# A change to a kernel

A Trainium2 kernel in raw Bass. Each change is traced through the code before it is run; then its result is given, and at the end why.

## The inputs

From the reference program:

~~~python
kernel_name = 'mk_seq_preln_d1_jaxref_r4_e8a406'
~~~

The reference program's inputs, by name, type and shape:

~~~text
L0_attn_residual: float32 [2, 2048, 256]
L0_attn_W_key: float32 [16, 256, 64]
L0_attn_W_query: float32 [16, 256, 64]
L0_attn_W_values: float32 [16, 256, 64]
L0_attn_W_output: float32 [16, 64, 256]
L0_attn_Bias_key: float32 [16, 64]
L0_attn_Bias_query: float32 [16, 64]
L0_attn_Bias_values: float32 [16, 64]
L0_attn_Bias_output: float32 [256]
L0_ffn_qweights: int32 [6, 256, 256]
L0_ffn_scales: float32 [6, 256, 16]
L0_ffn_biases: float32 [6, 256]
L0_ffn_lora_a: float32 [6, 32, 256]
L0_ffn_lora_b: float32 [6, 256, 32]
L0_ffn_ln_gamma: float32 [3, 256]
L0_ffn_ln_beta: float32 [3, 256]
~~~

## The kernel

This version passes the check below. Parts that the changes do not touch are left out, as marked.

~~~python
from contextlib import ExitStack
import numpy as np
import concourse.bass as bass
from concourse import mybir
F32 = mybir.dt.float32
F32R = mybir.dt.float32r
BF16 = mybir.dt.bfloat16
I32 = mybir.dt.int32
ALU = mybir.AluOpType
ACT = mybir.ActivationFunctionType
AX = mybir.AxisListType
P = 128
CH = 512
# ... lines 14 to 16 left out
NEVER = -1e30
LN_EPS = 1e-5
START = 1
# ... lines 20 to 40 left out
GROUPS = [3, 2, 1, 0]
TILES = [(g, tile) for g in GROUPS for tile in tiles_of(g)]
NT = len(TILES)
FIRST_TILE = {g: min(t for t in range(NT) if TILES[t][0] == g) for g in GROUPS}
FIRST_USE = {c: min(t for t in range(NT) if TILES[t][1][0][0] // 4 == c) for c in GROUPS}
LAST_TILE = {g: max(t for t in range(NT) if TILES[t][0] == g) for g in GROUPS}
# ... lines 47 to 60 left out
NPROJ = 12
PROJ_CHUNKS = [3, 2, 1, 0]
# ... lines 63 to 66 left out
HEAD = [slice(64 * h, 64 * h + 64) for h in range(2)]
# ... lines 68 to 75 left out
NUMS = 3
# ... lines 77 to 90 left out
NHALF = HALVES_TO[NT]
def half_index(i, t, h, half):
# ... lines 93 to 102 stand in the diff
    order = []
    for kind, n in FIRST_ORDER:
        if kind in ("proj", "max"):
# ... lines 106 to 125 left out
        kind = {"vt": "fin", "mt": "fin"}.get(use[0], use[0])
# ... lines 127 to 130 left out
    return first, users
# ... lines 132 to 138 stand in the diff
    qweights, w_scales, lora_a, lora_b = ffn_weights
    n_layers = qweights.shape[0]
    R = lora_a.shape[1]
    n_pairs = w_qkv[0].shape[0] // 2
    N = n_b * n_pairs
    S = 4 * CH
    with ExitStack() as ctx:
        def sb(name, shape, dt=F32):
            return ctx.enter_context(nc.sbuf_tensor(name, shape, dt))
        sems = []
        def sem(name):
            sems.append(ctx.enter_context(nc.semaphore(name)))
# ... lines 151 to 172 stand in the diff
        minus_half = sb("minus_half", [P, 4])
        stats = sb("stats", [P, 2, 4, 6])
        mv = sb("mv", [P, 2, 4, 2])
# ... lines 176 to 179 left out
        q_hi = sb("q_hi", [P, 2, S], F32R)
# ... lines 181 to 214 stand in the diff
        place, users = background(N, n_pairs)
        zeroed = sem("zeroed")
        shaped = sem("shaped")
        set_up = sem("set_up")
        consts = sem("consts")
        counted = sem("counted")
        w_loaded = sem("w_loaded")
        xs_loaded = [sem(f"xs_loaded{c}") for c in range(4)]
        gate_zeroed = sem("gate_zeroed")
        stats_done = sem("stats_done")
# ... lines 225 to 228 left out
        shift_done = sem("shift_done")
# ... lines 230 to 235 stand in the diff
        lora_turned = sem("lora_turned")
# ... lines 237 to 239 left out
        proj_done = sem("proj_done")
# ... lines 241 to 248 left out
        fin_read = sem("fin_read")
        den_read = sem("den_read")
        masked_row_in = sem("masked_row_in")
        s_ready = sem("s_ready")
        p_ready = sem("p_ready")
        pv_done = sem("pv_done")
        added = sem("added")
        added_last = sem("added_last")
        sums_ready = sem("sums_ready")
# ... lines 258 to 266 stand in the diff
        masked_num_ready = sem("masked_num_ready")
# ... lines 268 to 271 left out
        num_ready = sem("num_ready")
        o_ready = sem("o_ready")
        o_stored = [sem(f"o_stored{b}") for b in range(NUMS)]
        def cols(c):
            return slice(CH * c, CH * (c + 1))
# ... lines 277 to 280 left out
        def bank(kind, j, n, h=0):
            return ps_bg[:, (place[kind, j, n] + h) % BANKS, :]
        def reads(kind, j, c):
            return users[place[kind, j, c]][1]
        def nth(i, group):
            return 4 * i + 3 - group
        def ln_count(batch, c):
            return 4 * batch + PROJ_CHUNKS.index(c) + 1
# ... lines 289 to 294 stand in the diff
        with nc.Block() as block:
            @block.sync
# ... lines 297 to 302 stand in the diff
                            sp.dma_start(w_in[:, s, m, :].rearrange("p (n h) -> p n h", n=2),
                                         w_qkv[m].rearrange("(a n) (s p) h -> a s p n h", n=2, p=P)[pair, s]
                                         ).then_inc(w_loaded, 16)
                        sp.dma_start(bias[:, m:m + 1],
# ... lines 307 to 316 stand in the diff
                    for b, of in enumerate((slice(0, 4), slice(4, n_layers))):
# ... lines 318 to 345 stand in the diff
                                     "a (p e) -> p a e", e=16)).then_inc(e_sq_in, 16)
                def spread_masked(i, c):
                    if nth(i, c) >= 2:
                        sp.wait_ge(masked_num_ready, START + nth(i, c) - 1)
# ... lines 350 to 376 left out
                def store_heads(i, c):
                    sp.wait_ge(o_ready, START + nth(i, c) + 1)
                    sp.dma_start(ot[i // n_pairs, i % n_pairs, 3 - c], num[:, nth(i, c) % NUMS]
                                 ).then_inc(o_stored[nth(i, c) % NUMS], 16)
                load_x(0, 3)
# ... lines 382 to 437 stand in the diff
                    if more:
# ... lines 439 to 450 stand in the diff
                put_inverse(N - 1, 0)
# ... lines 452 to 456 left out
            def _(pool):
# ... lines 458 to 467 left out
                    g.tensor_tensor(shift[:, n % 2], minus_mean[:, n % 2], rstd[:, n % 2], ALU.mult).then_inc(shift_done, 1)
# ... lines 469 to 481 stand in the diff
                pool.wait_ge(counted, START + 1)
# ... lines 483 to 486 left out
                g.iota(keys_after[:, :, :, :], pattern=[[-CH, 4], [0, 2], [-1, 16]], base=S - 1,
                       channel_multiplier=-16, allow_small_or_imprecise_dtypes=True).then_inc(after_ready, 1)
                pool.wait_ge(shaped, START + 6)
# ... lines 490 to 497 stand in the diff
                for h in range(2):
                    g.memset(max_gate[64 * h:64 * h + 1, :].bitcast(F32), 1.0).then_inc(consts, 1)
# ... lines 500 to 506 left out
                def masked_part(i, group):
# ... lines 508 to 515 stand in the diff
                    pool.wait_ge(scale_in[group % 2], START + 32 * (2 * i + (3 - group) // 2 + 1))
                    pool.wait_ge(num_ready, START + n + 1)
                    g.tensor_tensor(num[:, n % NUMS, :], num[:, n % NUMS, :], scale[:, group % 2, :], ALU.mult
                                    ).then_inc(o_ready, 1)
                for i in range(N - 1):
                    n = 0
                    for t in range(LAST_TILE[1] + 1):
                        group, tile = TILES[t]
                        for c in (3, 2, 1):
                            if t == MASKED_TILE[c]:
# ... lines 526 to 531 stand in the diff
# ... lines 532 to 566 left out
            def _(pe):
                def bank_read(kind, j, n, h=0):
                    k = place[kind, j, n] + h
                    if k >= BANKS:
                        reader, count = users[k - BANKS]
                        pe.wait_ge({"proj": proj_read, "max": max_read, "fin": fin_read, "den": den_read, "ln": xs_ready,
# ... lines 573 to 586 stand in the diff
                    pe.wait_ge(xn_done, START + n)
                    for s in range(halves):
                        if batch:
                            bank_read("ln", batch, c, s)
                            to = bank("ln", batch, c, s)
# ... lines 592 to 605 stand in the diff
                                       start=(h == 0), stop=True, skip_group_check=True)
                    mm.then_inc(lora_turned, 1)
                def turn_weight(l):
# ... lines 609 to 611 left out
                    for s in range(halves):
                        for h in range(halves):
                            at = s * D + h * P
# ... lines 615 to 620 stand in the diff
                    mm.then_inc(w_summed, 1)
# ... lines 622 to 658 left out
                def scores_wait(i, t):
# ... lines 660 to 662 left out
                    if t == 0:
                        pe.wait_ge(proj_read, START + NPROJ * (i + 1))
                def scores(i, t, n):
# ... lines 666 to 671 stand in the diff
# ... lines 672 to 680 left out
                    for h in range(2):
                        pe.matmul(out[h], k_hi[HEAD[h], i % 2, keys], q_lo[HEAD[h], i % 2, q], start=False, stop=False,
                                  skip_group_check=True)
# ... lines 684 to 694 stand in the diff
                        for h in range(2):
                            last[h].then_inc(s_ready, 1)
# ... lines 697 to 774 left out
            def _(act):
# ... lines 776 to 786 left out
                def evacuate(j, kind, c, written):
                    act.wait_ge(fin_written, START + written)
                    if kind == "vt":
# ... lines 790 to 826 stand in the diff
                        act.wait_ge(w_summed, START + l - 1)
# ... lines 828 to 839 stand in the diff
                for k, (kind, c) in enumerate(FIN_FIRST[:-1]):
                    evacuate(0, kind, c, k + 1)
                def exponentials(i, t, n):
                    tile = TILES[t][1]
                    half = tile[n][3] // CH
# ... lines 845 to 866 left out
                for i in range(N):
                    for n in range(SLOTS):
# ... lines 869 to 876 left out
# ... lines 877 to 882 stand in the diff
                            if next_batch(i) is not None and TURN_AT[c] == n:
                                take_x(next_batch(i), c)
# ... lines 885 to 890 left out
            def _(dve):
                e = nc.vector
                def low(j, u):
# ... lines 894 to 896 left out
                        e.tensor_scalar(vt[:, cols(c)], bank("proj", j, u), bias[:, 2:3], None,
                                        ALU.add).then_inc(proj_read, 1)
# ... lines 899 to 901 left out
# ... lines 902 to 907 stand in the diff
                    for h in range(2):
                        of = bank("max", j, n, h)[:, 0:w]
# ... lines 910 to 923 left out
                def scan(j, c):
                    if c < 3:
# ... lines 926 to 941 stand in the diff
# ... lines 942 to 944 left out
                def invert(i, group):
# ... lines 946 to 948 left out
# ... lines 949 to 955 stand in the diff
                    e.tensor_tensor(by_group, by_group,
                                    sc_in[:, halves * l:halves * l + halves, :].rearrange("p h k -> p (h k)").unsqueeze(2)
                                    .to_broadcast([P, halves * D // 16, 16]), ALU.mult).then_inc(w_dequant, 1)
                def add_last(t):
# ... lines 960 to 972 left out
                    for kb, q0, w, at in tile:
                        for h in range(2):
# ... lines 975 to 978 left out
# ... lines 979 to 991 stand in the diff
# ... lines 992 to 994 left out
                def tile_stats(batch, c, t):
                    n = ln_count(batch, c)
                    b = n % 2
                    if t == 0:
# ... lines 999 to 1005 stand in the diff
                    dve.wait_ge(stats_done, START + 4 * n)
# ... lines 1007 to 1010 left out
                    e.tensor_scalar(var_eps[:, b], mv[:, b, :, 1], LN_EPS, None, ALU.add).then_inc(var_done, 1)
                def standardise(c):
                    n = ln_count(0, c)
# ... lines 1014 to 1020 stand in the diff
                    row_stats(0, c)
# ... lines 1022 to 1028 stand in the diff
                    elif what == "proj":
# ... lines 1030 to 1034 left out
                for i in range(N):
                    for n in range(SLOTS + 1):
# ... lines 1037 to 1055 left out
                        for c in PROJ_CHUNKS:
                            if next_batch(i) is not None and STATS_AT[c] <= n < STATS_AT[c] + 4:
# ... lines 1058 to 1063 stand in the diff
                            if n == INVERT_SLOT[g]:
# ... lines 1065 to 1074 left out
def feed_forward(nc, x, ot, home, w_out, b_out, biases, gamma, beta, out):
    n_chunks = x.shape[0]
    D = w_out.shape[1]
    halves = D // P
    n_pairs = w_out.shape[0] // P
    n_blk = gamma.shape[0]
    n_rounds = n_chunks // 2
    with ExitStack() as ctx:
        def sb(name, shape, dt=F32):
            return ctx.enter_context(nc.sbuf_tensor(name, shape, dt))
        sems = []
        def sem(name):
            sems.append(ctx.enter_context(nc.semaphore(name)))
            return sems[-1]
# ... lines 1089 to 1098 left out
        x_in = [sb(f"c_x_in{b}", [P, 4, D]) for b in range(2)]
# ... lines 1100 to 1104 left out
        stats = [sb(f"c_stats{L}", [P, 4, 6]) for L in range(LANES)]
        mv = [sb(f"c_mv{L}", [P, 4, 2]) for L in range(LANES)]
        var_eps = [sb(f"c_var{L}", [P, 4]) for L in range(LANES)]
        rstd = [sb(f"c_rstd{L}", [P, 4]) for L in range(LANES)]
        ps = [ctx.enter_context(nc.psum_tensor(f"c_ps{L}", [P, 2, CH], F32)) for L in range(LANES)]
        ps_y = [ps[L][:, :, :].rearrange("p b (t d) -> p (b t) d", d=D) for L in range(LANES)]
        wait_here = sb("c_wait_here", [P, 1])
        zeroed = sem("c_zeroed")
        ident_ready = sem("c_ident_ready")
        piece_loaded = [[sem(f"c_piece_loaded{g}_{p}") for p in range(PIECES)] for g in range(2)]
        w_loaded = sem("c_w_loaded")
# ... lines 1116 to 1121 left out
        stats_done = [sem(f"c_stats_done{L}") for L in range(LANES)]
# ... lines 1123 to 1415 left out
def program(nc, residual, w_key, w_query, w_values, w_output, b_key, b_query, b_values, b_output,
            qweights, scales, biases, lora_a, lora_b, ln_gamma, ln_beta, out):
    B, S, D = residual.shape
    n_heads, _, H = w_key.shape
    n_chunks = B * S // CH
    halves = D // P
    n_pairs = n_heads // 2
    ot = nc.dram_tensor("heads_turned", [B, n_pairs, 4, P, CH], F32).ap()
    x = residual.rearrange("b (c t p) d -> (b c) p t d", c=S // CH, p=P)
    y = out.rearrange("b (c t p) d -> (b c) p t d", c=S // CH, p=P)
# ... lines 1426 to 1435 stand in the diff
        "L0_ffn_qweights", "L0_ffn_scales", "L0_ffn_biases", "L0_ffn_lora_a", "L0_ffn_lora_b",
# ... lines 1437 to 1451 left out
~~~

## The check

Each version is built for the chip and then run in the instruction-level simulator with its race detector on. The run must end, and the outputs must be finite and agree with the reference within bounds. A version can fail by a data race, a semaphore race, a deadlock, NaN or inf, wrong values, a read of memory that it has not written, or a refusal by the build. The simulator fills memory that was never written with NaN and refuses most reads of bytes that still belong to an earlier tile. The race detector takes semaphore waits and drains, with what follows from them, as order. Queue order serves between TensorE's matmuls and transposes, except in the row-tile case below; on another engine it does not order a compute instruction's write after an earlier compute instruction's read, whatever the distance. It also counts as data races, when nothing orders them, two engines on one PSUM bank and 32-partition quadrant, reads included; two matmuls from different row tiles of one tiling mode into one bank and quadrant; and two Pool instructions in which different Q7 cores both read or both write the same 16 partitions, the cores being counted from each operand's start partition. A wait on an engine's compute instruction covers its earlier compute instructions. Most reads of SBUF or PSUM bytes last written under another tensor's name are refused, padding included.

## Change 1, to the kernel above

~~~diff
--- before.py
+++ after.py
@@ -93,10 +93,12 @@
     return NHALF * i + HALVES_TO[t] + 2 * half + h
 def tile_end(i, t):
     return NHALF * i + HALVES_TO[t + 1]
-STATS_AT = {3: 50, 2: 56, 1: 78, 0: 84}
-RSTD_TILE = {3: 10, 2: 11, 1: 14, 0: 15}
-XN_AT = {3: 67, 2: 73, 1: 93, 0: 99}
-TURN_AT = {3: 76, 2: 82, 1: 102, 0: 108}
+STATS_AT = {3: 50, 2: 56, 1: 84, 0: 90}
+RSTD_TILE = {3: 10, 2: 11, 1: 15, 0: 16}
+XN_AT = {3: 67, 2: 73, 1: 99, 0: 105}
+TURN_AT = {3: 76, 2: 82, 1: 108, 0: 114}
+W_HIGH_AT = 64
+W_LOW_TILE = 12
 N_LAYERS = 6
 CODES_AT = [105, 106, 113, 114]
 def background(n_pairs_in_all, n_pairs):
@@ -132,7 +134,7 @@
 FIN_FIRST = [("vt", 3), ("vt", 2), ("vt", 1), ("mt", 3), ("mt", 2), ("mt", 1), ("mt", 0)]
 FIRST_FIN_AT = [8, 14, 16, LAST_MAX[3] + 3, LAST_MAX[2] + 3, LAST_MAX[1] + 3, NMAX]
 NFIRST = len(FIN_FIRST)
-def attention(nc, x, w_qkv, b_qkv, ffn_weights, max_kept, kept, inverses, ot, home):
+def attention(nc, x, w_qkv, b_qkv, ffn_weights, max_kept, kept, inverses, x_kept, ot, home):
     n_chunks, _, _, D = x.shape
     halves = D // P
     n_b = n_chunks // 4
@@ -151,22 +153,24 @@
             return sems[-1]
         ident = sb("ident", [P, P])
         ident_bf = sb("ident_bf", [P, P], BF16)
-        never_later = sb("never_later", [P, 2, 2, P], BF16)
+        never_later = sb("never_later", [P, 3, P], BF16)
         max_gate = sb("max_gate", [P, P], F32R)
-        mask_q = sb("mask_q", [P, CH])
+        mask_q = sb("mask_q", [P, CH], BF16)
         ones64 = sb("ones64", [P, 64])
-        ones_row = sb("ones_row", [P, CH], BF16)
+        one_col = sb("one_col", [P, 1])
         keys_after = sb("keys_after", [32, 4, 2, 16])
         masked_bias = sb("masked_bias", [P, 1])
         w_in = sb("w_in", [P, halves, 3, P])
+        w_hi = sb("w_hi", [P, halves, 3, P], F32R)
+        w_lo = sb("w_lo", [P, halves, 3, P], F32R)
+        x_part = sb("x_part", [P, 2, 2, halves, CH], F32R)
         bias = sb("bias", [P, 3])
-        xs = home.rearrange("p (c s t) -> p c s t", c=4, s=halves)
         vt = sb("vt", [P, S])
         q_bf = sb("q_bf", [P, S], BF16)
         k_bf = sb("k_bf", [P, S], BF16)
         partial = sb("partial", [P, 2, 16, 5])
         neg_max = sb("neg_max", [P, 4, 8])
-        rows = sb("rows", [40, 4, P], F32R)
+        rows = sb("rows", [40, 2, P], F32R)
         m_row, e8 = rows[0:8], rows[32:40].bitcast(F32)
         junk = sb("junk", [P, BANKS, CH], BF16)
         wait_here = sb("wait_here", [P, 4])
@@ -181,34 +185,34 @@
         q_lo = sb("q_lo", [P, 2, S], F32R)
         k_hi = sb("k_hi", [P, 2, S], F32R)
         k_lo = sb("k_lo", [P, 2, S], F32R)
-        max_rows = sb("max_rows", [P, S], F32R)
+        max_rows = sb("max_rows", [P, 2, CH], F32R)
         v = sb("v", [P, 16, P])
-        v_from = sb("v_from", [P, 4, CH + 1])
+        v_from = home[:, 2 * halves * CH:].rearrange("p (c t) -> p c t", c=4)
         probs = [sb(f"probs{h}", [P, NP_SLOTS, 2 * CH]) for h in range(2)]
         acc = [sb(f"acc{h}", [P, 2, CH]) for h in range(2)]
         e_sq = sb("e_sq", [32, 4, 2, 16])
         masked_den = sb("masked_den", [32, 2, 4, 2, 16])
         e0 = sb("e0", [P, 2, CH])
-        masked_num = sb("masked_num", [P, CH])
         num = sb("num", [P, NUMS, CH])
         den_rows = sb("den_rows", [P, CH])
         den_sq = sb("den_sq", [32, 2, 16])
         inverse = sb("inverse", [32, 2, 16])
         scale = sb("scale", [P, 2, CH])
-        chunk_rows = [xs[:, c].rearrange("p s (u d) -> p (s u) d", d=D) for c in range(4)]
+        rows_at = [home[:, 4 * D * k:4 * D * (k + 1)].rearrange("p (u d) -> p u d", d=D) for k in range(4)]
         staged = [vt[:, :].rearrange("p (l t) -> p l t", l=4),
                   q_bf[:, :].bitcast(F32).rearrange("p (l t) -> p l t", l=2)]
         lora_in = k_bf[:, :].bitcast(F32).rearrange("p (l t) -> p l t", l=2)
         w_q = ([staged[0][:, l].bitcast(I32).rearrange("p (h d) -> p h d", h=halves) for l in range(4)]
                + [staged[1][:, l].bitcast(I32).rearrange("p (h d) -> p h d", h=halves) for l in range(2)])
         w_unit = [t.bitcast(F32) for t in w_q]
-        la_in = [xs[0:R, 3, l // 2, (l % 2) * D:(l % 2 + 1) * D] for l in range(4)]
+        la_home = home[0:R, 3 * halves * CH:4 * halves * CH].rearrange("r (l d) -> r l d", d=D)
+        la_in = [la_home[:, l, :] for l in range(4)]
         la_in += [lora_in[0:R, 0, l * D:(l + 1) * D] for l in range(2)]
         lbt = [lora_in[0:R, 1, l * D:(l + 1) * D] for l in range(2)]
         lb_in = w_in[:, 0].rearrange("p m h -> p (m h)").rearrange("p (l e) -> p l e", e=R)
         sc_in = w_in[:, 1].rearrange("p m h -> p (m h)")[:, 0:n_layers * halves * (D // 16)].rearrange(
             "p (l g) -> p l g", g=D // 16)
-        w_t = [xs[:, l // 2, l % 2, :] for l in range(n_layers)]
+        w_t = [home[:, l * CH:(l + 1) * CH] for l in range(n_layers)]
         ps_s = ctx.enter_context(nc.psum_tensor("ps_s", [P, SCORE_BANKS, CH], F32))
         ps_bg = ctx.enter_context(nc.psum_tensor("ps_bg", [P, BANKS, CH], F32))
         ps_o = ctx.enter_context(nc.psum_tensor("ps_o", [P, CH], F32))
@@ -230,6 +234,12 @@
         xn_done = sem("xn_done")
         x_turned = sem("x_turned")
         xs_ready = sem("xs_ready")
+        x_high = sem("x_high")
+        x_out = [sem(f"x_out{b}") for b in range(2)]
+        x_in = [sem(f"x_in{b}") for b in range(2)]
+        w_high = sem("w_high")
+        w_ready = sem("w_ready")
+        la_loaded = sem("la_loaded")
         ffn_w_loaded = sem("ffn_w_loaded")
         w_units = sem("w_units")
         w_dequant = sem("w_dequant")
@@ -258,9 +268,9 @@
         tail_ready = sem("tail_ready")
         after_ready = sem("after_ready")
         above_ready = sem("above_ready")
-        row_kept = sem("row_kept")
+        row_kept = [sem(f"row_kept{b}") for b in range(2)]
         e_ready = sem("e_ready")
-        e_kept = sem("e_kept")
+        e_kept = [sem(f"e_kept{b}") for b in range(2)]
         e_sq_in = sem("e_sq_in")
         e0_in = [sem(f"e0_in{b}") for b in range(2)]
         masked_den_ready = sem("masked_den_ready")
@@ -289,6 +299,19 @@
         def xs_ready_count(batch, c):
             done = PROJ_CHUNKS.index(c) + 1
             return done if batch == 0 else 4 + 8 * (batch - 1) + 2 * done
+        def turned(batch, c, s):
+            if batch:
+                return bank("ln", batch, c, s)
+            return ps_s[:, s] if ln_count(0, c) % 2 else (ps_s[:, 2], ps_o[:, :])[s]
+        def x_rows(batch, c):
+            k = PROJ_CHUNKS.index(c)
+            return rows_at[k % 2 if batch else k]
+        def kept_count(j, c):
+            return 16 * (2 * j + (1 if c >= 2 else 2))
+        def x_slot(c):
+            return PROJ_CHUNKS.index(c) % 2
+        def x_high_count(batch, c, s):
+            return 8 * batch + 2 * PROJ_CHUNKS.index(c) + s + 1
         def next_batch(i):
             return (i + 2) // n_pairs if (i + 2) % n_pairs == 0 and i + 2 < N else None
         start_counts(nc, sems)
@@ -297,6 +320,7 @@
             def _(sp):
                 def load_weights(j):
                     sp.wait_ge(proj_read, START + NPROJ * j)
+                    sp.wait_ge(w_ready, START + j)
                     pair = j % n_pairs
                     for m in range(3):
                         for s in range(halves):
@@ -307,10 +331,24 @@
                                      b_qkv[m].rearrange("(a n) (h o) -> a (n h) o", n=2, o=1)[pair]
                                      ).then_inc(w_loaded, 16)
                 def load_x(batch, c):
-                    sp.wait_ge(proj_done, START + NPROJ * n_pairs * batch)
-                    sp.dma_start(chunk_rows[c], x[4 * batch + c]).then_inc(xs_loaded[c], 16)
+                    if batch:
+                        before = PROJ_CHUNKS.index(c) - 2
+                        sp.wait_ge(x_turned, START + 4 * batch + (before + 1 if before >= 0 else 0))
+                    sp.dma_start(x_rows(batch, c), x[4 * batch + c]).then_inc(xs_loaded[c], 16)
+                def keep_x(batch, c):
+                    sp.wait_ge(xs_ready, START + xs_ready_count(batch, c))
+                    sp.dma_start(x_kept[batch, c], x_part[:, x_slot(c)].bitcast(F32)).then_inc(x_out[x_slot(c)], 16)
+                def load_parts(j, k):
+                    sp.wait_ge(proj_done, START + (NPROJ * j + 3 * (k - 1) if k >= 2 else NPROJ * (j - 1) + 3 * (k + 3)))
+                    sp.wait_ge(x_out[k % 2], START + 32 * (j // n_pairs + 1))
+                    sp.dma_start(x_part[:, k % 2].bitcast(F32), x_kept[j // n_pairs, PROJ_CHUNKS[k]]
+                                 ).then_inc(x_in[k % 2], 16)
+                def load_la():
+                    sp.wait_ge(masked_num_ready, START + 4 * N)
+                    sp.dma_start(la_home, lora_a[0:4].rearrange("l r d -> r l d")).then_inc(la_loaded, 16)
                 def load_ffn_weights():
                     sp.wait_ge(proj_read, START + NPROJ * N)
+                    sp.wait_ge(w_ready, START + N)
                     sp.wait_ge(max_read, START + 2 * NMAX * N)
                     sp.wait_ge(sums_ready, START + 4 * N)
                     sp.wait_ge(fin_written, START + fin_before(N - 1, fin_index("vt", 0)) + 1)
@@ -318,28 +356,30 @@
                         n_of = of.stop - of.start
                         sp.dma_start(staged[b][:, 0:n_of].bitcast(I32).rearrange("p l (h d) -> p (l h) d", h=halves),
                                      qweights[of].rearrange("l (h p) d -> p (l h) d", p=P)).then_inc(ffn_w_loaded, 16)
-                    sp.dma_start(xs[0:R, 3].rearrange("r s (u d) -> r (s u) d", d=D),
-                                 lora_a[0:4].rearrange("l r d -> r l d")).then_inc(ffn_w_loaded, 16)
                     sp.dma_start(lora_in[0:R, 0].rearrange("r (l d) -> r l d", d=D),
                                  lora_a[4:n_layers].rearrange("l r d -> r l d")).then_inc(ffn_w_loaded, 16)
                     sp.dma_start(sc_in, w_scales.rearrange("l (h p) g -> p (l h) g", p=P)).then_inc(ffn_w_loaded, 16)
                     sp.dma_start(lb_in, lora_b.rearrange("l (h p) r -> p (l h) r", p=P)).then_inc(ffn_w_loaded, 16)
                 def keep_max(j, c):
                     sp.wait_ge(fin_read, START + reads("mt", j, c))
-                    sp.dma_start(max_kept[j % 2, c], m_row[:, c, :].bitcast(F32)).then_inc(row_kept, 16)
+                    sp.dma_start(max_kept[j % 2, c], m_row[:, c % 2, :].bitcast(F32)
+                                 ).then_inc(row_kept[c % 2], 16)
                 def install_max(j, c):
-                    if j:
-                        sp.wait_ge(pv_done, START + NT * (j - 1) + LAST_TILE[c] + 1)
-                    sp.wait_ge(row_kept, START + 16 * (nth(j, c) + 1))
+                    if c < 2:
+                        sp.wait_ge(s_ready, START + tile_end(j, LAST_TILE[c + 2]))
+                    elif j:
+                        sp.wait_ge(s_ready, START + tile_end(j - 1, LAST_TILE[c - 2]))
+                    sp.wait_ge(row_kept[c % 2], START + kept_count(j, c))
                     for h in range(2):
-                        sp.dma_start(max_rows[64 * h:64 * h + 1, cols(c)].bitcast(F32),
+                        sp.dma_start(max_rows[64 * h:64 * h + 1, c % 2, :].bitcast(F32),
                                      max_kept[j % 2, c, 4 * h:4 * h + 4].rearrange("r (o t) -> o (r t)", o=1)
                                      ).then_inc(row_in[c], 16)
                 def keep_masked(j, c):
                     sp.wait_ge(e_ready, START + nth(j, c) + 1)
-                    sp.dma_start(kept[j % 2, c], e8[:, c, :]).then_inc(e_kept, 16)
+                    sp.dma_start(kept[j % 2, c], e8[:, c % 2, :]).then_inc(e_kept[c % 2], 16)
                 def load_masked(i):
-                    sp.wait_ge(e_kept, START + 64 * (i + 1))
+                    for b in range(2):
+                        sp.wait_ge(e_kept[b], START + 32 * (i + 1))
                     sp.wait_ge(masked_den_ready, START + i)
                     sp.dma_start(e_sq[:, :, :, :].rearrange("p g h e -> p (g h) e"),
                                  kept[i % 2].rearrange("g (h r) t -> (g h) (r t)", h=2).rearrange(
@@ -382,56 +422,73 @@
                 load_weights(0)
                 for c in (2, 1, 0):
                     load_x(0, c)
+                for c in PROJ_CHUNKS:
+                    keep_x(0, c)
                 sp.wait_ge(consts, START + 2)
+                load_parts(1, 0)
+                load_parts(1, 1)
                 load_weights(1)
-                for k, (kind, c) in enumerate(FIN_FIRST):
+                for kind, c in FIN_FIRST:
                     if kind == "mt":
                         keep_max(0, c)
                         keep_masked(0, c)
-                        install_max(0, c)
+                        if c >= 2:
+                            install_max(0, c)
                 for i in range(N):
                     more = i + 1 < N
                     if i:
                         spread_inverse(i - 1, 1)
                         take_den(i - 1, 0)
-                        install_max(i, 0)
+                        install_max(i, 2)
                         put_inverse(i - 1, 0)
                     load_masked(i)
                     spread_masked(i, 3)
+                    if more:
+                        load_parts(i + 1, 2)
                     if i:
                         spread_inverse(i - 1, 0)
                         store_heads(i - 1, 1)
                     spread_masked(i, 2)
+                    if more:
+                        load_parts(i + 1, 3)
                     if i:
                         store_heads(i - 1, 0)
                     if i + 1 == N:
                         load_ffn_weights()
                     if i + 2 < N:
+                        if next_batch(i) is None:
+                            load_parts(i + 2, 0)
+                            load_parts(i + 2, 1)
                         load_weights(i + 2)
-                        if (i + 2) % n_pairs == 0:
-                            for c in PROJ_CHUNKS:
-                                load_x((i + 2) // n_pairs, c)
+                    if next_batch(i) is not None:
+                        for c in PROJ_CHUNKS[0:2]:
+                            load_x(next_batch(i), c)
                     spread_masked(i, 1)
                     masked_rows(i, 3)
+                    install_max(i, 1)
                     take_den(i, 3)
                     put_inverse(i, 3)
                     spread_inverse(i, 3)
                     if more:
                         keep_max(i + 1, 3)
                         keep_masked(i + 1, 3)
-                    if more:
-                        install_max(i + 1, 3)
                     spread_masked(i, 0)
+                    install_max(i, 0)
                     masked_rows(i, 2)
+                    if next_batch(i) is not None:
+                        for c in PROJ_CHUNKS[2:4]:
+                            load_x(next_batch(i), c)
+                        for c in PROJ_CHUNKS[0:2]:
+                            keep_x(next_batch(i), c)
                     store_heads(i, 3)
                     if more:
                         keep_max(i + 1, 2)
                         keep_masked(i + 1, 2)
                     take_den(i, 2)
-                    if more:
-                        install_max(i + 1, 2)
                     put_inverse(i, 2)
                     masked_rows(i, 1)
+                    if more:
+                        install_max(i + 1, 3)
                     spread_inverse(i, 2)
                     take_den(i, 1)
                     masked_rows(i, 0)
@@ -439,12 +496,16 @@
                         keep_max(i + 1, 1)
                         keep_masked(i + 1, 1)
                     put_inverse(i, 1)
-                    if more:
-                        install_max(i + 1, 1)
                     store_heads(i, 2)
                     if more:
                         keep_max(i + 1, 0)
                         keep_masked(i + 1, 0)
+                    if next_batch(i) is not None:
+                        for c in PROJ_CHUNKS[2:4]:
+                            keep_x(next_batch(i), c)
+                        load_parts(i + 2, 0)
+                        load_parts(i + 2, 1)
+                load_la()
                 spread_inverse(N - 1, 1)
                 take_den(N - 1, 0)
                 store_heads(N - 1, 1)
@@ -469,13 +530,13 @@
                 g.memset(minus_half[:, :], -0.5).then_inc(zeroed, 1)
                 for tile in (ident, ident_bf, mask_q):
                     g.memset(tile[:, :], 0.0).then_inc(zeroed, 1)
-                g.memset(never_later[:, :, :, :], 0.0).then_inc(zeroed, 1)
+                g.memset(never_later[:, :, :], 0.0).then_inc(zeroed, 1)
                 pool.wait_ge(zeroed, START + 5)
                 for tile in (ident, ident_bf):
                     g.affine_select(out=tile[:, :], in_=tile[:, :], compare_op=ALU.not_equal, fill=1.0,
                                     base=0, pattern=[[-1, P]], channel_multiplier=1).then_inc(shaped, 1)
-                g.affine_select(out=never_later[:, :, :, :], in_=never_later[:, :, :, :], compare_op=ALU.is_ge, fill=NEVER,
-                                base=0, pattern=[[-64, 2], [64, 2], [-1, P]], channel_multiplier=1).then_inc(shaped, 1)
+                g.affine_select(out=never_later[:, :, :], in_=never_later[:, :, :], compare_op=ALU.is_ge, fill=NEVER,
+                                base=-64, pattern=[[64, 3], [-1, P]], channel_multiplier=1).then_inc(shaped, 1)
                 tri = mask_q[:, CH - P:CH]
                 g.affine_select(out=tri, in_=tri, compare_op=ALU.is_ge, fill=NEVER,
                                 base=0, pattern=[[-1, P]], channel_multiplier=1).then_inc(shaped, 1)
@@ -490,8 +551,14 @@
                 pool.wait_ge(after_ready, START + 1)
                 g.memset(max_gate[:, :].bitcast(F32), 0.0).then_inc(gate_zeroed, 1)
                 pool.wait_ge(gate_zeroed, START + 1)
+                def weights_low(j):
+                    pool.wait_ge(w_high, START + j + 1)
+                    g.tensor_tensor(w_lo[:, :, :, :], w_in[:, :, :, :], w_hi[:, :, :, :].bitcast(F32), ALU.subtract
+                                    ).then_inc(w_ready, 1)
                 for c in PROJ_CHUNKS:
                     invert_root(0, c)
+                    if c == 3:
+                        weights_low(0)
                 pool.wait_ge(xn_done, START + len(PROJ_CHUNKS))
                 pool.wait_ge(rstd_done, START + len(PROJ_CHUNKS))
                 pool.wait_ge(set_up, START + 1)
@@ -508,8 +575,9 @@
                     n = nth(i, group)
                     pool.wait_ge(e0_in[group % 2], START + 32 * (2 * i + (3 - group) // 2 + 1))
                     pool.wait_ge(sums_ready, START + 4 * i + (3 - group) + 1)
-                    pool.wait_ge(num_ready, START + n)
-                    g.tensor_tensor(masked_num[:, :], v_from[:, group, 1:CH + 1],
+                    if n >= NUMS:
+                        pool.wait_ge(o_stored[n % NUMS], START + 16 * (n // NUMS))
+                    g.tensor_tensor(num[:, n % NUMS, :], v_from[:, group, 1:CH + 1],
                                     e0[:, group % 2, :], ALU.mult).then_inc(masked_num_ready, 1)
                 def normalise(i, group):
                     n = nth(i, group)
@@ -526,6 +594,8 @@
                                 masked_part(i, c)
                         if t == MASKED_DEN_TILE:
                             masked_denominators(i)
+                        if t == W_LOW_TILE and i + 2 < N:
+                            weights_low(i + 2)
                         for c in (1, 0):
                             if i and t == NORMAL_TILE[c]:
                                 normalise(i - 1, c)
@@ -573,14 +643,18 @@
                                     "lora": lora_ready, "weight": wt_ready}[reader], START + count)
                 def project(j, u):
                     c, m = PROJ_CHUNKS[u // 3], u % 3
+                    k = u // 3
                     if u == 0:
-                        pe.wait_ge(w_loaded, START + 144 * (j + 1))
-                    if m == 0:
-                        pe.wait_ge(xs_ready, START + xs_ready_count(j // n_pairs, c))
+                        pe.wait_ge(w_ready, START + j + 1)
+                    if m == 0 and j == 0:
+                        pe.wait_ge(xs_ready, START + xs_ready_count(0, c))
+                    elif m == 0:
+                        pe.wait_ge(x_in[k % 2], START + 16 * (2 * (j - 1) + k // 2 + 1))
                     bank_read("proj", j, u)
-                    for s in range(halves):
-                        mm = pe.matmul(bank("proj", j, u), w_in[:, s, m, :], xs[:, c, s, :],
-                                       start=(s == 0), stop=(s == halves - 1))
+                    products = [(w_of, z, s) for s in range(halves) for w_of, z in ((w_hi, 0), (w_hi, 1), (w_lo, 0))]
+                    for n, (w_of, z, s) in enumerate(products):
+                        mm = pe.matmul(bank("proj", j, u), w_of[:, s, m, :], x_part[:, k % 2, z, s, :],
+                                       start=(n == 0), stop=(n == len(products) - 1))
                     mm.then_inc(proj_done, 1)
                 def turn_x(batch, c):
                     n = ln_count(batch, c)
@@ -592,14 +666,14 @@
                         else:
                             if n >= 3:
                                 pe.wait_ge(xs_ready, START + n - 2)
-                            to = ps_s[:, s] if n % 2 else (ps_s[:, 2], ps_o)[s]
+                            to = turned(0, c, s)
                         for t in range(4):
-                            mm = pe.transpose(to[:, t * P:(t + 1) * P], chunk_rows[c][:, t, s * P:(s + 1) * P],
+                            mm = pe.transpose(to[:, t * P:(t + 1) * P], x_rows(batch, c)[:, t, s * P:(s + 1) * P],
                                               ident[:, :])
                     mm.then_inc(x_turned, 1)
                 def turn_lora(l):
                     if l == 0:
-                        pe.wait_ge(ffn_w_loaded, START + 16 * 6)
+                        pe.wait_ge(ffn_w_loaded, START + 16 * 5)
                     bank_read("lora", 0, l)
                     for h in range(halves):
                         mm = pe.matmul(bank("lora", 0, l)[0:R, h * P:(h + 1) * P], lb_in[:, halves * l + h, :], ident[:, :],
@@ -615,6 +689,7 @@
                             pe.matmul(to[:, at:at + P], w_unit[l][:, h, s * P:(s + 1) * P], ident[:, :],
                                       start=(s == 0 and h == 0), stop=False, skip_group_check=True)
                     pe.wait_ge(lora_ready, START + l + 1)
+                    pe.wait_ge(la_loaded, START + 16)
                     for s in range(halves):
                         mm = pe.matmul(to[:, s * D:(s + 1) * D], la_in[l][:, s * P:(s + 1) * P],
                                        lbt[l % 2], start=False, stop=True, skip_group_check=True)
@@ -666,6 +741,7 @@
                     group, tile = TILES[t]
                     kb, q0, w, at = tile[n]
                     q = slice(CH * group + q0, CH * (group + 1))
+                    of_rows = max_rows[:, group % 2, q0:CH]
                     diagonal = kb // 4 == group
                     blocks = halves_of(t)[at // CH]
                     out = []
@@ -684,11 +760,11 @@
                     for h in range(2):
                         pe.matmul(out[h], k_lo[HEAD[h], i % 2, keys], q_hi[HEAD[h], i % 2, q], start=False, stop=False,
                                   skip_group_check=True)
-                    last = [pe.matmul(out[h], max_gate[HEAD[h], :], max_rows[HEAD[h], q], start=False,
+                    last = [pe.matmul(out[h], max_gate[HEAD[h], :], of_rows[HEAD[h], :], start=False,
                                       stop=not diagonal, skip_group_check=True) for h in range(2)]
                     if diagonal:
                         for part in range(2):
-                            last = [pe.matmul(out[h][:, 64 * part:64 * part + 64], never_later[HEAD[h], h, part, :],
+                            last = [pe.matmul(out[h][:, 64 * part:64 * part + 64], never_later[HEAD[h], part + 1 - h, :],
                                               ident_bf[HEAD[h], 64 * h:64 * h + 64], start=False, stop=(part == 1),
                                               skip_group_check=True) for h in range(2)]
                     if n == blocks[-1]:
@@ -790,37 +866,43 @@
                         nc.scalar.copy(v[:, 4 * c:4 * c + 4, :].rearrange("p b h -> p (b h)"), bank("vt", j, c)
                                        ).then_inc(fin_read, 1)
                     else:
-                        act.wait_ge(row_kept, START + 64 * j)
-                        nc.scalar.copy(m_row[:, c, :], bank("mt", j, c)[0:8, 0:P]).then_inc(fin_read, 1)
+                        if nth(j, c) >= 2:
+                            act.wait_ge(row_kept[c % 2], START + kept_count(j, c) - 16)
+                        nc.scalar.copy(m_row[:, c % 2, :], bank("mt", j, c)[0:8, 0:P]).then_inc(fin_read, 1)
                         masked_weight(j, c)
                 def masked_weight(j, c):
                     act.wait_ge(fin_read, START + reads("mt", j, c))
-                    act.wait_ge(e_kept, START + 64 * j)
-                    nc.scalar.activation(e8[:, c, :], m_row[:, c, :].bitcast(F32), ACT.Relu,
+                    if nth(j, c) >= 2:
+                        act.wait_ge(e_kept[c % 2], START + kept_count(j, c) - 16)
+                    nc.scalar.activation(e8[:, c % 2, :], m_row[:, c % 2, :].bitcast(F32), ACT.Relu,
                                          scale=-SCORE_SCALE).then_inc(above_ready, 1)
                     act.wait_ge(above_ready, START + nth(j, c) + 1)
-                    nc.scalar.activation(e8[:, c, :], e8[:, c, :], ACT.Exp, bias=masked_bias[32:40, 0:1],
+                    nc.scalar.activation(e8[:, c % 2, :], e8[:, c % 2, :], ACT.Exp, bias=masked_bias[32:40, 0:1],
                                          scale=-1.0).then_inc(e_ready, 1)
                 def standardise_tile(batch, c, t):
                     n = ln_count(batch, c)
                     b = n % 2
                     if t == 0:
                         act.wait_ge(shift_done, START + n - 4)
-                    last = nc.scalar.activation(chunk_rows[c][:, t, :], chunk_rows[c][:, t, :], ACT.Identity,
+                    last = nc.scalar.activation(x_rows(batch, c)[:, t, :], x_rows(batch, c)[:, t, :], ACT.Identity,
                                                 bias=shift[:, b, t:t + 1], scale=rstd[:, b, t:t + 1])
                     if t == 3:
                         last.then_inc(xn_done, 1)
                 def take_x(batch, c):
                     act.wait_ge(x_turned, START + ln_count(batch, c))
-                    if batch == 0:
-                        if ln_count(0, c) % 2:
-                            nc.scalar.copy(xs[:, c], ps_s[:, 0:2]).then_inc(xs_ready, 1)
-                        else:
-                            nc.scalar.copy(xs[:, c, 0], ps_s[:, 2])
-                            nc.scalar.copy(xs[:, c, 1], ps_o[:, :]).then_inc(xs_ready, 1)
-                    else:
-                        for s in range(halves):
-                            nc.scalar.copy(xs[:, c, s], bank("ln", batch, c, s)).then_inc(xs_ready, 1)
+                    k = PROJ_CHUNKS.index(c)
+                    if batch:
+                        act.wait_ge(proj_done, START + NPROJ * n_pairs * batch)
+                    elif k >= 2:
+                        act.wait_ge(proj_done, START + 3 * (k - 1))
+                    if k >= 2:
+                        act.wait_ge(x_out[k % 2], START + 16 * (2 * batch + 1))
+                    for s in range(halves):
+                        nc.scalar.copy(x_part[:, k % 2, 0, s, :], turned(batch, c, s)).then_inc(x_high, 1)
+                def weights_high(j):
+                    act.wait_ge(w_loaded, START + 144 * (j + 1))
+                    act.wait_ge(proj_done, START + NPROJ * j)
+                    nc.scalar.copy(w_hi[:, :, :, :], w_in[:, :, :, :]).then_inc(w_high, 1)
                 def take_lora(l):
                     act.wait_ge(lora_turned, START + l + 1)
                     if l >= 2:
@@ -828,12 +910,12 @@
                     nc.scalar.copy(lbt[l % 2], bank("lora", 0, l)[0:R, 0:D]).then_inc(lora_ready, 1)
                 def take_weight(l):
                     act.wait_ge(w_summed, START + l + 1)
+                    act.wait_ge(masked_num_ready, START + 4 * N)
                     nc.scalar.copy(w_t[l], bank("weight", 0, l)).then_inc(wt_ready, 1)
+                weights_high(0)
                 for what, n in FIRST_ORDER:
                     if what == "turn":
                         take_x(0, n)
-                        if n == 3:
-                            act.wait_ge(w_loaded, START + 144)
                     elif what == "proj":
                         high(0, n)
                 act.wait_ge(consts, START + 2)
@@ -877,6 +959,8 @@
                         for k, (kind, c, at) in enumerate(FIN):
                             if at == n and kind != "den" and pair_of(i, kind, c) < N:
                                 evacuate(pair_of(i, kind, c), kind, c, fin_before(i, k) + 1)
+                        if n == W_HIGH_AT and i + 2 < N:
+                            weights_high(i + 2)
                         for c in PROJ_CHUNKS:
                             if next_batch(i) is not None and XN_AT[c] <= n < XN_AT[c] + 4:
                                 standardise_tile(next_batch(i), c, n - XN_AT[c])
@@ -902,6 +986,14 @@
                     e.scalar_tensor_tensor(low_part[:, j % 2, cols(c)], bank("proj", j, u), bias[:, m:m + 1],
                                            high_part[:, j % 2, cols(c)].bitcast(F32), ALU.add, ALU.subtract
                                            ).then_inc(proj_read, 1)
+                def x_low(batch, c):
+                    k = PROJ_CHUNKS.index(c)
+                    for s in range(halves):
+                        dve.wait_ge(x_high, START + x_high_count(batch, c, s))
+                        low = e.tensor_tensor(x_part[:, k % 2, 1, s, :], turned(batch, c, s),
+                                              x_part[:, k % 2, 0, s, :].bitcast(F32), ALU.subtract)
+                        if batch or s == halves - 1:
+                            low.then_inc(xs_ready, 1)
                 def take_max(j, n):
                     qb, u, w = MAX_UNITS[n]
                     c = qb // 4
@@ -926,16 +1018,14 @@
                         dve.wait_ge(sums_ready, START + 4 * j + (3 - c))
                         e.tensor_copy(v_from[:, c, CH:CH + 1], v_from[:, c + 1, 0:1]).then_inc(tail_ready, 1)
                         dve.wait_ge(tail_ready, START + 3 * j + (3 - c))
-                    e.tensor_tensor_scan(out=v_from[:, c, 0:CH][:, ::-1], data0=ones_row[:, :],
+                    e.tensor_tensor_scan(out=v_from[:, c, 0:CH][:, ::-1], data0=one_col[:, 0:1].to_broadcast([P, CH]),
                                          data1=vt[:, cols(c)][:, ::-1], initial=v_from[:, c, CH:CH + 1],
                                          op0=ALU.mult, op1=ALU.add).then_inc(sums_ready, 1)
                 def take_numerator(i, group):
                     n = nth(i, group)
                     dve.wait_ge(pv_done, START + NT * i + LAST_TILE[group] + 1)
                     dve.wait_ge(masked_num_ready, START + n + 1)
-                    if n >= NUMS:
-                        dve.wait_ge(o_stored[n % NUMS], START + 16 * (n // NUMS))
-                    e.tensor_tensor(num[:, n % NUMS, :], ps_o[:, :], masked_num[:, :], ALU.add).then_inc(num_ready, 1)
+                    e.tensor_tensor(num[:, n % NUMS, :], ps_o[:, :], num[:, n % NUMS, :], ALU.add).then_inc(num_ready, 1)
                 def sum_denominators(i, group):
                     n = nth(i, group)
                     dve.wait_ge(fin_written, START + fin_before(i, fin_index("den", group)) + 1)
@@ -949,7 +1039,7 @@
                     e.reciprocal(inverse[:, :, :], den_sq[:, :, :]).then_inc(inverse_ready, 1)
                 def dequantise(l):
                     if l == 0:
-                        dve.wait_ge(ffn_w_loaded, START + 16 * 6)
+                        dve.wait_ge(ffn_w_loaded, START + 16 * 5)
                     e.tensor_scalar(w_unit[l], w_q[l], 1.0 / 7.5, -1.0, ALU.mult, ALU.add).then_inc(w_units, 1)
                     dve.wait_ge(w_units, START + l + 1)
                     by_group = w_unit[l].rearrange("p h (k e) -> p (h k) e", e=16)
@@ -979,13 +1069,13 @@
                             n += 1
                 e.memset(partial[:, :, :, 0:4], 3 * NEVER)
                 e.memset(partial[:, :, :, 4:5], MASKED_RAW)
-                e.memset(ones_row[:, :], 1.0).then_inc(counted, 1)
+                e.memset(one_col[:, :], 1.0).then_inc(counted, 1)
                 e.memset(ones64[:, :], 1.0)
                 e.memset(v_from[:, 3, CH:CH + 1], 0.0)
                 e.memset(den_rows[0:65, :], 0.0)
                 e.memset(masked_bias[:, :], MASKED)
                 e.memset(neg_max[:, :, :], 0.0)
-                e.memset(max_rows[:, :].bitcast(F32), 0.0).then_inc(set_up, 1)
+                e.memset(max_rows[:, :, :].bitcast(F32), 0.0).then_inc(set_up, 1)
                 dve.wait_ge(shaped, START + 6)
                 dve.wait_ge(set_up, START + 1)
                 def row_stats(batch, c):
@@ -999,7 +1089,7 @@
                         dve.wait_ge(xs_loaded[c], START + 16 * (batch + 1))
                         if n >= 3:
                             dve.wait_ge(xn_done, START + n - 2)
-                    e.bn_stats(stats[:, b, t, :], chunk_rows[c][:, t, :]).then_inc(stats_done, 1)
+                    e.bn_stats(stats[:, b, t, :], x_rows(batch, c)[:, t, :]).then_inc(stats_done, 1)
                 def chunk_stats(batch, c):
                     n = ln_count(batch, c)
                     b = n % 2
@@ -1014,7 +1104,7 @@
                     b = n % 2
                     dve.wait_ge(rstd_done, START + n)
                     for t in range(4):
-                        last = e.tensor_scalar(chunk_rows[c][:, t, :], chunk_rows[c][:, t, :], mv[:, b, t, 0:1],
+                        last = e.tensor_scalar(x_rows(0, c)[:, t, :], x_rows(0, c)[:, t, :], mv[:, b, t, 0:1],
                                                rstd[:, b, t:t + 1], ALU.subtract, ALU.mult)
                     last.then_inc(xn_done, 1)
                 for c in (3, 2):
@@ -1022,7 +1112,9 @@
                     standardise(c)
                 dve.wait_ge(w_loaded, START + 144)
                 for what, n in FIRST_ORDER:
-                    if what == "stats":
+                    if what == "turn":
+                        x_low(0, n)
+                    elif what == "stats":
                         row_stats(0, n)
                     elif what == "norm":
                         standardise(n)
@@ -1058,6 +1150,8 @@
                                 tile_stats(next_batch(i), c, n - STATS_AT[c])
                             if next_batch(i) is not None and n == STATS_AT[c] + 4:
                                 chunk_stats(next_batch(i), c)
+                            if next_batch(i) is not None and n == TURN_AT[c]:
+                                x_low(next_batch(i), c)
                         if i == N - 1 and n % 6 == 1 and n // 6 <= LAST_TILE[1]:
                             add_last(n // 6)
                         for g in GROUPS:
@@ -1426,10 +1520,11 @@
     max_kept = nc.dram_tensor("maxima", [2, 4, 8, P], F32).ap()
     kept = nc.dram_tensor("masked_weights", [2, 4, 8, P], F32).ap()
     inverses = nc.dram_tensor("inverse_sums", [2, 2, CH], F32).ap()
-    with nc.sbuf_tensor("home", [P, 4 * halves * CH], F32) as home_tensor:
+    x_kept = nc.dram_tensor("high_and_low_x", [B, 4, P, 2, halves, CH], F32).ap()
+    with nc.sbuf_tensor("home", [P, 4 * halves * CH + 4], F32) as home_tensor:
         home = home_tensor[:, :]
         attention(nc, x, [w_query, w_key, w_values], [b_query, b_key, b_values], (qweights, scales, lora_a, lora_b),
-                  max_kept, kept, inverses, ot, home)
+                  max_kept, kept, inverses, x_kept, ot, home)
         feed_forward(nc, x, ot, home, w_output.rearrange("n h e -> (n h) e"), b_output, biases, ln_gamma, ln_beta, y)
 _INS = ["L0_attn_residual", "L0_attn_W_key", "L0_attn_W_query", "L0_attn_W_values", "L0_attn_W_output",
         "L0_attn_Bias_key", "L0_attn_Bias_query", "L0_attn_Bias_values", "L0_attn_Bias_output",
~~~

### Trace

1. The hunks in order, without judgement.
- Slot tables: `STATS_AT`, `RSTD_TILE`, `XN_AT` and `TURN_AT` move; `W_HIGH_AT = 64` and `W_LOW_TILE = 12` are new.
- Buffers: `never_later` and `mask_q` shrink, and `ones_row` becomes `one_col`. `w_hi`, `w_lo` and `x_part` are new. `rows` and `max_rows` get two slots. `v_from` moves into `home`, and `masked_num` goes.
- Views: `rows_at`, `la_home` and `w_t` now lie over `home`.
- Semaphores: `x_high`, `x_out[2]`, `x_in[2]`, `w_high`, `w_ready` and `la_loaded` are new; `row_kept` and `e_kept` become pairs.
- SP: `load_weights`, `load_x`, `keep_x`, `load_parts`, `load_la`, `load_ffn_weights`, `install_max` and the queue order.
- Pool: `weights_low`, and `masked_part` now writes `num`.
- PE: `project` uses three products per half; `turn_x`, the `la_loaded` wait, two-slot `max_rows` and three-slot `never_later`.
- ACT: `take_x` writes only high parts, `weights_high`, and `masked_weight` with two slots.
- DVE: `x_low`, `scan` with a broadcast, and an in-place `take_numerator`.
- `program`: `x_kept` is added and `home` grows by 4 columns.

2. `never_later`: does the new index give the same triangle? The old value was `p - 64*h + 64*part - col`. The new slot `part + 1 - h` with base -64 gives `-64 + 64*(part+1-h) + p - col`, the same expression. Slots range over 0, 1 and 2. This closes.

3. `home`: with D = 256 and halves = 2 the width is 4096 + 4 = 4100 columns. `v_from` takes columns 2048 to 4099, 2052 in all, 513 per chunk, as `v_from[:, c, CH:CH+1]` needs. The set-up memset of chunk 3's tail touches column 4099, while `rows_at[3]` ends at 4095. No overlap. Batch 0 rows k = 2 and 3 lie over `v_from`; PE reads them before the scans, because each scan needs `vt` from projections that depend on `x_turned` and `xs_ready`. For later batches only `rows_at[0:2]` are used, columns 0 to 2047. This closes on the printed lines.

4. PSUM for the high and low split: ACT copies `turned(...,s)` and increments `x_high`; DVE waits `x_high_count(batch, c, s)`. For batch 0, chunk 3 the counts are 1 and 2, and for chunk 0 they are 7 and 8. While DVE reads half 0, ACT may read half 1, which is a different bank (`ps_s[:, 0]`/`ps_s[:, 1]`, or `ps_s[:, 2]`/`ps_o`). The Trainium skill's PSUM page makes one bank and quadrant the collision unit, so these do not collide.

5. `x_part` slots: chunk index 2 in slot 0 waits `proj_done` START+3 and `x_out[0]` START+16, so the readers of index 0 are finished. Index 3 waits START+6 and `x_out[1]`. `load_parts(1, 0)` waits `proj_done` 9, the last use of slot 0 by pair 0; `load_parts(1, 1)` waits 12. `x_in[0]` reaches 16 for j=1, k=0, 32 for k=2 and 48 for j=2, k=0, matching `16 * (2*(j-1) + k//2 + 1)`. The k=2 load waits for projections that waited on the k=0 load, so increments stay ordered. No fault here.

6. `row_kept[b]`: chunk 3 of pair 0 is the first on slot 1, and `kept_count` gives 16; chunk 1 gives 32. ACT's overwrite by chunk 1 waits `kept_count - 16` = 16. For pair 1, chunk 3 waits 48 - 16 = 32. The counts agree.

7. Weights: who makes `w_ready` reach each waited value? The waiting lines are `pe.wait_ge(w_ready, START + j + 1)` at `u == 0`, `sp.wait_ge(w_ready, START + j)` in `load_weights`, and `sp.wait_ge(w_ready, START + N)` in `load_ffn_weights`. The only increment is in `weights_low(j)`, one each, behind `pool.wait_ge(w_high, START + j + 1)`. The only increment of `w_high` is in `weights_high(j)`. All these names are new, so every call has to be on an added line.

8. Calls of `weights_high`: `weights_high(0)` before the `FIRST_ORDER` loop, and `weights_high(i + 2)` at `n == W_HIGH_AT` when `i + 2 < N`. Calls of `weights_low`: `weights_low(0)` after the inversion for chunk 3, and `weights_low(i + 2)` at `t == W_LOW_TILE`. The arguments are 0, 2, 3, ..., N-1. Is there a call with 1? The hunk headers leave no room for an unseen one: in ACT, `-828,12 +910,12` and the next `-877 +959` both have offset 82. In Pool, the hunk at `+551,14` adds 6, taking offset 61 to 67, and the next hunk starts at `-508 +575`, offset 67. No line for pair 1 exists.

9. The run by hand. After the prologue `w_high` = START+1 and `w_ready` = START+1. `load_weights(1)` waits START+1 and passes, so the raw weights land. PE reaches `project(1, 0)`, which waits `w_ready` START+2. Pool's next `weights_low` is for j=2 and waits `w_high` START+3. ACT's next `weights_high` is for j=2 and waits `w_loaded` START+432. That needs `load_weights(2)`, which waits `proj_read` START+24, and those increments follow the projections of pair 1. The circle is PE to Pool to ACT to SP to DVE to PE.

10. Could the left-out placement of the projections break the circle? The totals settle it independently. At most 1 + (N-2) = N-1 increments of `w_ready` exist, while `load_ffn_weights` waits START+N and PE's last pair waits START+N. For N=2 no later call is made at all, yet pair 1 still waits START+2. The wait cannot be met on any schedule.

11. Other places, briefly. Space: `w_hi` and `w_lo` add 6144 bytes, `x_part` 16384 and `home` 16, while about 17.7 KB is removed, net about 4.9 KB; the total cannot be formed from the printed lines. Operands: PE reads F32R for both sides, and Pool's subtraction has SBUF operands only. `take_weight` overwrites `home` only after `masked_num_ready` START+4*N. `masked_part` writes `num` behind `o_stored`, whose wait moved from DVE to Pool, and `take_numerator` still waits `masked_num_ready`. Nothing there precedes the stall.

12. The forecast: the missing high and low split for pair 1 leaves `w_ready` one increment short, and PE stalls at the start of pair 1's projections on every schedule. A refusal over space remains only a small possibility. The run is expected to stop with engines waiting for ever.

Verdict before the run: it deadlocks (chance of passing: 3 in 100).

### Result

The version deadlocked.

~~~text
DeadlockException: Deadlock detected!
simulate(): machine quiescent with 28 timeline(s) still parked — deadlock:
  core 0 I-19920: parked on SemWait { wait: SyncWait { sync_type: semaphore, id: 135, ant_name: Some("proj_done"), wait_mode: sem_ge_imm, wait_value: Some(14), wait_reg: None }, receive_overhead_ns: 8 }
  core 0 I-216: parked on SemWait { wait: SyncWait { sync_type: semaphore, id: 135, ant_name: Some("proj_done"), wait_mode: sem_ge_imm, wait_value: Some(16), wait_reg: None }, receive_overhead_ns: 0 }
  core 0 I-2393: parked on SemWait { wait: SyncWait { sync_type: semaphore, id: 151, ant_name: Some("p_ready"), wait_mode: sem_ge_imm, wait_value: Some(13), wait_reg: None }, receive_overhead_ns: 8 }
  core 0 I-24405: parked on SemWait { wait: SyncWait { sync_type: semaphore, id: 136, ant_name: Some("hi_ready"), wait_mode: sem_ge_imm, wait_value: Some(10), wait_reg: None }, receive_overhead_ns: 7 }
[cut]
~~~

## Trying a fix

Steps 7 to 10 found this fault. `proj_done` 16 is START+15, the `load_parts(1, 2)` wait; 14 is START+13, the first projection of pair 1, which needs `w_ready` 2. The printed message is cut. Both calls for pair 1 must be supplied.

~~~diff
--- before.py
+++ after.py
@@ -586,4 +586,5 @@
                     g.tensor_tensor(num[:, n % NUMS, :], num[:, n % NUMS, :], scale[:, group % 2, :], ALU.mult
                                     ).then_inc(o_ready, 1)
+                weights_low(1)
                 for i in range(N - 1):
                     n = 0
@@ -922,4 +923,5 @@
                 for k, (kind, c) in enumerate(FIN_FIRST[:-1]):
                     evacuate(0, kind, c, k + 1)
+                weights_high(1)
                 def exponentials(i, t, n):
                     tile = TILES[t][1]
~~~

`load_weights(1)` needs only pair 0's projections and `w_ready` START+1, so both new waits can be met. Pool gets there after `consts`, which SP needs first. `w_ready` then reaches START+N, and pair 0's readers are behind `proj_done` START+12. No space is added. The remaining risk is a fault hidden later: `la_loaded` against the unseen order of the last pair, or values under the new slot tables. Passing is more likely than not. Chance of passing: 72 in 100.

The patched version passed the check.

The run confirms that the two calls together break the circle of waits; neither call was run alone, and the patched version was not run on a chip. This cures the fault and gives up nothing of the change. "needs `w_ready` 2" should read 3, or two increments. "needs only pair 0's projections" leaves out the waits on `x_out` that SP meets first in `load_parts(1, 0)` and `load_parts(1, 1)`. The line that waits for `proj_done` 14 is left out, and PE's wait on `w_ready` is not in the printed part of the message; that PE stops there follows from the circle of waits in step 9.

## Why change 1 failed

The rule is in the code: a wait for at least a count is met only if the reachable increments add up to it, and `weights_low` holds the sole increment of `w_ready`. Before the change PE waited for `w_loaded` START + 144 * (j + 1), which `load_weights(0)`, `load_weights(1)` and `load_weights(i + 2)` supplied for every pair.

On a chip. It would hang too, as the skill's page on hangs lists unsatisfiable semaphore waits; not run.

The trace in hindsight. The forecast was right. Steps 8 and 10 decided it, by the arguments of the calls and the count of increments.

Step 3 is false where it says "This closes on the printed lines". By the data alone `scan(0, 3)` needs only chunk 3's values, while `v_from` chunk 3 covers columns 3587 to 4099 and `rows_at[3]`, chunk 0's rows, covers 3072 to 4095. That chunk 0 is turned first rests on the left-out `FIRST_ORDER` and scan placement. The patched version keeps these lines and met no fault.

Step 11 left the space total open; the build accepted it, since the simulator ran.

To carry over. When a change puts a new preparation stage with its own semaphore before a pipelined consumer, list the arguments of every producer call, prologue and loop, and compare their count with the values that the consumers wait for. A loop from i = 0 that prepares pair i + 2 leaves pair 0 and pair 1 to calls of their own.
